# Late shared-expert add, one-hot product on GpSimd, and grouped expert-index loads in the routed-tile pipeline

A Trainium2 kernel in raw Bass, reviewed for correctness before it was run.

## The reference

~~~python
import numpy as np
import jax
import jax.numpy as jnp
def _softmax(x, axis=-1):
    return jax.nn.softmax(x, axis=axis)
def _gelu(x):
    return jax.nn.gelu(x, approximate=True)
def _silu(x):
    return jax.nn.silu(x)
def _sigmoid(x):
    return jax.nn.sigmoid(x)
def _layernorm(x, axis=-1, eps=1e-05):
    m = jnp.mean(x, axis=axis, keepdims=True)
    v = jnp.var(x, axis=axis, keepdims=True)
    return (x - m) / jnp.sqrt(v + eps)
def _scatter_add(tgt, idx, src, axis=0):
    return tgt.at[idx].add(src)
def _segment_sum(src, seg, n):
    return jax.ops.segment_sum(src, seg, n)
kernel_name = 'mk_xattn_ffn_d1_seqx_r8_9f8753'
def setup_inputs(seed: int=0):
    np.random.seed(seed)
    _w = jnp.asarray
    def _rec_inputs():
        import jax
        import jax.numpy as jnp
        _rk = jax.random.key(seed)
        x = -0.0003929 + 0.9999 * jax.random.normal(jax.random.fold_in(_rk, 1), (8, 256, 128), jnp.float32)
        _lenS = 256 - jax.random.randint(jax.random.fold_in(_rk, 7), (8,), 0, max(1, 256 // 4) + 1, jnp.int32)
        _lenS2 = 1601 - jax.random.randint(jax.random.fold_in(_rk, 8), (8,), 0, max(1, 1601 // 4) + 1, jnp.int32)
        _ctx_512P = jax.random.normal(jax.random.fold_in(_rk, 11), (8, 16, 64), jnp.float32)
        _ctx_512c = jax.random.dirichlet(jax.random.fold_in(_rk, 511), 0.3 * jnp.ones((16,), jnp.float32), (8, 1601))
        _ctx_512t = jnp.einsum('bsk,bkd->bsd', _ctx_512c, _ctx_512P)
        _ctx_512t = _ctx_512t * jax.lax.rsqrt(jnp.mean(jnp.square(_ctx_512t)) + 1e-12) * 0.953939
        ctx_512 = 4.13588e-05 + 0.999923 * (_ctx_512t + 0.3 * jax.random.normal(jax.random.fold_in(_rk, 611), (8, 1601, 64), jnp.float32))
        return (x, ctx_512)
    x, ctx_512 = _rec_inputs()
    def _L0_xattn_setup():
        import jax, jax.numpy as jnp
        import numpy as np
        B, LQ, LK = (8, 256, 256)
        QD, KD, VD = (128, 64, 64)
        key = jax.random.key(seed)
        ks = jax.random.split(key, 9)
        s = 0.02
        return {'query': jax.random.normal(ks[0], (B, LQ, QD), jnp.float32), 'key': jax.random.normal(ks[1], (B, LK, KD), jnp.float32), 'value': jax.random.normal(ks[2], (B, LK, VD), jnp.float32), 'Wq': jax.random.normal(ks[3], (QD, QD), jnp.float32) * s, 'bq': jnp.zeros((QD,), jnp.float32), 'Wk': jax.random.normal(ks[4], (KD, QD), jnp.float32) * s, 'bk': jnp.zeros((QD,), jnp.float32), 'Wv': jax.random.normal(ks[5], (VD, QD), jnp.float32) * s, 'bv': jnp.zeros((QD,), jnp.float32)}
    _L0_xattn_all = _L0_xattn_setup()
    _L0_xattn_in = {k: v for k, v in _L0_xattn_all.items() if k in ('Wq', 'bq', 'Wk', 'bk', 'Wv', 'bv')}
    del _L0_xattn_all
    def _L0_ffn_setup():
        import jax, jax.numpy as jnp
        import numpy as np
        D, H, O, E, TOPK = (128, 512, 128, 8, 2)
        B, S = (4, 128)
        key = jax.random.key(seed)
        ks = jax.random.split(key, 12)
        std = 0.02
        return {'hidden_states': jax.random.normal(ks[0], (B, S, D), dtype=jnp.float32), 'norm_weight': jnp.ones((D,), dtype=jnp.float32), 'router_w': jax.random.normal(ks[1], (E, D), dtype=jnp.float32) * std, 'sw1': jax.random.normal(ks[2], (D, H), dtype=jnp.float32) * (1.0 / np.sqrt(D)), 'sb1': jnp.zeros((H,), dtype=jnp.float32), 'sw2': jax.random.normal(ks[3], (H, O), dtype=jnp.float32) * (1.0 / np.sqrt(H)), 'sb2': jnp.zeros((O,), dtype=jnp.float32), 'ew1': jax.random.normal(ks[4], (E, D, H), dtype=jnp.float32) * (1.0 / np.sqrt(D)), 'eb1': jnp.zeros((E, H), dtype=jnp.float32), 'ew2': jax.random.normal(ks[5], (E, H, O), dtype=jnp.float32) * (1.0 / np.sqrt(H)), 'eb2': jnp.zeros((E, O), dtype=jnp.float32)}
    _L0_ffn_all = _L0_ffn_setup()
    _L0_ffn_in = {k: v for k, v in _L0_ffn_all.items() if k in ('norm_weight', 'router_w', 'sw1', 'sb1', 'sw2', 'sb2', 'ew1', 'eb1', 'ew2', 'eb2')}
    del _L0_ffn_all
    return {'x': x, 'ctx_512': ctx_512, 'L0_xattn_Wq': _L0_xattn_in['Wq'], 'L0_xattn_bq': _L0_xattn_in['bq'], 'L0_xattn_Wk': _L0_xattn_in['Wk'], 'L0_xattn_bk': _L0_xattn_in['bk'], 'L0_xattn_Wv': _L0_xattn_in['Wv'], 'L0_xattn_bv': _L0_xattn_in['bv'], 'L0_ffn_norm_weight': _L0_ffn_in['norm_weight'], 'L0_ffn_router_w': _L0_ffn_in['router_w'], 'L0_ffn_sw1': _L0_ffn_in['sw1'], 'L0_ffn_sb1': _L0_ffn_in['sb1'], 'L0_ffn_sw2': _L0_ffn_in['sw2'], 'L0_ffn_sb2': _L0_ffn_in['sb2'], 'L0_ffn_ew1': _L0_ffn_in['ew1'], 'L0_ffn_eb1': _L0_ffn_in['eb1'], 'L0_ffn_ew2': _L0_ffn_in['ew2'], 'L0_ffn_eb2': _L0_ffn_in['eb2']}
def reference(x, ctx_512, L0_xattn_Wq, L0_xattn_bq, L0_xattn_Wk, L0_xattn_bk, L0_xattn_Wv, L0_xattn_bv, L0_ffn_norm_weight, L0_ffn_router_w, L0_ffn_sw1, L0_ffn_sb1, L0_ffn_sw2, L0_ffn_sb2, L0_ffn_ew1, L0_ffn_eb1, L0_ffn_ew2, L0_ffn_eb2):
    import jax
    import jax.numpy as jnp
    def _L0_xattn_ref(query, key, value, Wq, bq, Wk, bk, Wv, bv):
        import jax, jax.numpy as jnp
        import numpy as np
        B, LQ, LK = (8, 256, 256)
        QD, KD, VD = (128, 64, 64)
        q = jnp.einsum('bld,de->ble', query, Wq) + bq
        k = jnp.einsum('bld,de->ble', key, Wk) + bk
        v = jnp.einsum('bld,de->ble', value, Wv) + bv
        scores = jnp.einsum('bqe,bke->bqk', q, k)
        attn = jax.nn.softmax(scores, axis=-1)
        out = jnp.einsum('bqk,bke->bqe', attn, v)
        return out
    def _L0_ffn_ref(hidden_states, norm_weight, router_w, sw1, sb1, sw2, sb2, ew1, eb1, ew2, eb2):
        import jax, jax.numpy as jnp
        import numpy as np
        D, H, O, E, TOPK = (128, 512, 128, 8, 2)
        B, S = (4, 128)
        b, s, d = hidden_states.shape
        var = jnp.mean(jnp.square(hidden_states), axis=-1, keepdims=True)
        normed = hidden_states * jax.lax.rsqrt(var + 1e-08) * norm_weight
        shared = jnp.maximum(normed @ sw1 + sb1, 0.0) @ sw2 + sb2
        flat = normed.reshape(-1, d)
        T = flat.shape[0]
        probs = jax.nn.sigmoid(flat @ router_w.T)
        scores, idx = jax.lax.top_k(probs, TOPK)
        w = scores / (jnp.sum(scores, axis=-1, keepdims=True) + 1e-06)
        comb = jnp.zeros((T, E), dtype=flat.dtype)
        comb = comb.at[jnp.arange(T)[:, None], idx].add(w)
        h = jnp.maximum(jnp.einsum('td,edh->teh', flat, ew1) + eb1[None, :, :], 0.0)
        eo = jnp.einsum('teh,eho->teo', h, ew2) + eb2[None, :, :]
        routed = jnp.einsum('teo,te->to', eo, comb)
        return shared + routed.reshape(b, s, -1)
    x = x + _L0_xattn_ref(_layernorm(x, axis=-1), ctx_512, ctx_512, L0_xattn_Wq, L0_xattn_bq, L0_xattn_Wk, L0_xattn_bk, L0_xattn_Wv, L0_xattn_bv)
    x = x + _L0_ffn_ref(_layernorm(x, axis=-1), L0_ffn_norm_weight, L0_ffn_router_w, L0_ffn_sw1, L0_ffn_sb1, L0_ffn_sw2, L0_ffn_sb2, L0_ffn_ew1, L0_ffn_eb1, L0_ffn_ew2, L0_ffn_eb2)
    return x
_drawn_inputs = setup_inputs
def setup_inputs(seed=0):
    import zlib
    import numpy as np
    out = dict(_drawn_inputs(seed))
    spreads = {'L0_xattn_bq': (0.0, 0.278),
     'L0_xattn_bk': (0.0, 0.8),
     'L0_xattn_bv': (0.0, 0.1),
     'L0_ffn_norm_weight': (1.0, 0.2),
     'L0_ffn_sb1': (0.0, 0.1),
     'L0_ffn_sb2': (0.0, 0.1),
     'L0_ffn_eb1': (0.0, 0.1),
     'L0_ffn_eb2': (0.0, 0.1)}
    factors = {}
    for name, (base, spread) in spreads.items():
        noise = np.random.default_rng([zlib.crc32(name.encode()), seed]).standard_normal(out[name].shape)
        drawn = base * np.exp(spread * noise) if base else spread * noise
        out[name] = jnp.asarray(drawn.astype(out[name].dtype))
    for name, factor in factors.items():
        out[name] = (out[name] * factor).astype(out[name].dtype)
    return out
~~~

## The kernel before

This version passed the check below.

Parts that the change does not touch are left out, as marked.

~~~python
from contextlib import ExitStack
import concourse.bass as bass
from concourse import mybir
F32 = mybir.dt.float32
F32R = mybir.dt.float32r
ALU = mybir.AluOpType
ACT = mybir.ActivationFunctionType
AX = mybir.AxisListType.X
P = 128
def wait(eng, sem, value):
    if not (isinstance(value, int) and value <= 0):
        eng.wait_ge(sem, value)
class Chain:
    def __init__(self, eng, sem):
        self.eng, self.sem, self.base, self.n = eng, sem, 0, 0
    def step(self, ins):
        ins.then_inc(self.sem, 1)
        self.n += 1
        self.eng.wait_ge(self.sem, self.base + self.n)
    def enter(self, i, per_round):
        self.first, self.per_round = self.n, per_round
        self.base = (i - 1) * per_round
# ... lines 23 to 25 left out
def xattn_moe_kernel(nc, x, ctx, Wq, bq, Wk, bk, Wv, bv, nw, router_w, sw1, sb1, sw2, sb2,
                     ew1, eb1, ew2, eb2, out):
    B, LQ, D = x.shape
    NK, KD = ctx.shape[1:]
    E, _, H = ew1.shape
    T = B * LQ
    NT = T // P
    HB = H // P
    KT = NK // P
    TAIL = NK - KT * P
    TAILE = TAIL + TAIL % 2
    NKT = KT + 1
    NE = E + 1
    CH = 512
    NC = T // CH
    SH = NC * HB
    TOPK = 2
    KJ = TOPK * NT
    SLT = TOPK * T // P + E - 1
    SLW = SLT + SLT % 2
    NCOL = HB + 4
    PAIRS = B // 2
    assert D == P and LQ == 2 * P and 2 * KD == P and T % CH == 0 and B % 2 == 0
    GROUPS = [(a, min(a + 4, NKT)) for a in range(0, NKT, 4)]
    NG = len(GROUPS)
# ... lines 51 to 54 left out
    yn_d = nc.dram_tensor("normed_scratch", (T + 1, D), F32, kind="Internal").ap()
    eo_d = nc.dram_tensor("expert_out_scratch", (TOPK * T + SLT * P, D), F32, kind="Internal").ap()
    with ExitStack() as st:
        def sb(name, shape, dt=F32, ctx_=None):
            return (ctx_ or st).enter_context(nc.sbuf_tensor(name, shape, dt))
        def sem(name):
            return st.enter_context(nc.semaphore(name))
# ... lines 62 to 64 left out
        W = sb("W", [P, 2, NE, 2 * H], F32R)
# ... lines 66 to 162 left out
        ps = st.enter_context(nc.psum_tensor("ps", [P, 8, 512], F32))
        S = ps[:, 0:4, :].rearrange("p a b -> p (a b)")
        PT = [ps[:, 4, :], ps[:, 5, :]]
        PV = ps[0:KD, 6, 0:LQ]
        MI = ps[:, 7, :]
# ... lines 168 to 185 left out
        exp_done = sem("exp_done")
        pt_full = sem("pt_full")
        pt0_out, pt1_out = sem("pt0_out"), sem("pt1_out")
        pv_done, oT_out = sem("pv_done"), sem("oT_out")
        o_done, x1_out = sem("o_done"), sem("x1_out")
        yT_full, yTh_out, yT_out = sem("yT_full"), sem("yTh_out"), sem("yT_out")
        lg_full = sem("lg_full")
        xb_out, bqk_out, rinv_out = sem("xb_out"), sem("bqk_out"), sem("rinv_out")
        nexp, sel_out, pos_full, slots_out = sem("nexp"), sem("sel_out"), sem("pos_full"), sem("slots_out")
        inv_full, tables = sem("inv_full"), sem("tables")
        equal_out, ties_out = sem("equal_out"), sem("ties_out")
        iotas, iotas_r = sem("iotas"), sem("iotas_r")
        yn_st, bias_in, eo_in = sem("yn_st"), sem("bias_in"), [sem("eo_in0"), sem("eo_in1")]
        up_done, relu_out, split_out = sem("up_done"), sem("relu_out"), sem("split_out")
        down_done = sem("down_done")
        shared_out, sT_full, sT_out = sem("shared_out"), sem("sT_full"), sem("sT_out")
        rows_out = sem("rows_out")
        gathered, scattered = [sem("gathered0"), sem("gathered1")], [sem("scattered0"), sem("scattered1")]
        tx_full, txh_out, txl_out, tup_full, tup_out = sem("tx_full"), sem("txh_out"), sem("txl_out"), sem("tup_full"), sem("tup_out")
        th_full, thh_out, thl_out, td_full, ty_half, ty_out = sem("th_full"), sem("thh_out"), sem("thl_out"), sem("td_full"), sem("ty_half"), sem("ty_out")
        comb_out, out_st = sem("comb_out"), sem("out_st")
        def there(i):
            return not isinstance(i, int) or 0 <= i < SLT
        def slot_tiles(eng, cycle):
            for i in range(4):
                cycle(i // 2, i % 2)
            with eng.Fori(2, SLT // 2 - 1) as h:
                cycle(h, 0)
                cycle(h, 1)
            for i in range(SLT // 2 * 2 - 2, SLT + 3):
                cycle(i // 2, i % 2)
        PROJECT_AT, YT_AT, LOGITS_AT, TIES_AT = 1, 7, 8, 12
        block = st.enter_context(nc.Block())
        @block.sync
        def _(sp):
            def load_keys(dst, b, done):
                nc.sync.dma_start(dst[:, 0:KT, :], ctx[b, 0:KT * P, :].rearrange("(p j) d -> p j d", j=KT)).then_inc(done, 16)
                nc.sync.dma_start(dst[0:TAIL, KT, :], ctx[b, KT * P:NK, :]).then_inc(done, 16)
            def load_weights(w1, w2, u):
                nc.sync.dma_start(wraw[u][:, 0:H], w1).then_inc(w_in[u], 16)
                nc.sync.dma_start(wraw[u][:, H:2 * H].rearrange("p (j o) -> p j o", j=HB),
                                  w2.rearrange("(j p) o -> p j o", p=P)).then_inc(w_in[u], 16)
            nc.sync.dma_start(xa[:, 0:4, :], xt[:, 0:4, :]).then_inc(x_in0, 16)
            nc.sync.dma_start(wq_s[:], Wq).then_inc(setup_in, 16)
            nc.sync.dma_start(wk_s[:], Wk).then_inc(setup_in, 16)
            nc.sync.dma_start(rows[0:HB, :], sb1.rearrange("(j p) -> j p", p=P)).then_inc(setup_in, 16)
            for r, v in ((BQ, bq), (BK, bk), (NW, nw), (SB2, sb2)):
                nc.sync.dma_start(rows[r:r + 1, :], v.rearrange("(a p) -> a p", a=1)).then_inc(setup_in, 16)
# ... lines 234 to 239 left out
            load_keys(craw[1], 1, ctx_in[1])
            nc.sync.dma_start(xa[:, 4:NT, :], xt[:, 4:NT, :]).then_inc(x_in1, 16)
            load_weights(sw1, sw2, 0)
            load_weights(ew1[0], ew2[0], 1)
            load_keys(cpv[0], 0, cpv_in[0])
            load_keys(cpv[1], 1, cpv_in[1])
            def store_normed(b):
                sp.wait_ge(ln2, b + 1)
                nc.sync.dma_start(yn_d[bass.ts(b, LQ), :].rearrange("(s p) d -> p s d", p=P), yn[:]).then_inc(yn_st, 16)
            def batch(b, u, last):
                if not last:
                    wait(sp, c_split, b + 1)
                    load_keys(craw[u], b + 2, ctx_in[u])
                if not (isinstance(b, int) and b < 2):
                    store_normed(b - 2)
                if not (last and u == 1):
                    wait(sp, w_split, b + 1)
                    load_weights(ew1[b + 1], ew2[b + 1], u)
                if not (isinstance(b, int) and (b == 0 or b == B - 1)):
                    wait(sp, pv_done, b)
                    load_keys(cpv[1 - u], b + 1, cpv_in[1 - u])
            batch(0, 0, False)
# ... lines 262 to 269 left out
            sp.wait_ge(x1_out, B)
            nc.sync.dma_start(b1B[:], eb1.partition_broadcast(P)).then_inc(bias_in, 16)
            nc.sync.dma_start(b2B[:], eb2.partition_broadcast(P)).then_inc(bias_in, 16)
            sp.wait_ge(scattered[0], 16 * ((SLT + 1) // 2))
            sp.wait_ge(scattered[1], 16 * (SLT // 2))
            for c in range(2):
                for k in range(TOPK):
# ... lines 277 to 279 left out
            for c in range(4):
                t = slice(c * NT // 4, (c + 1) * NT // 4)
                sp.wait_ge(comb_out, c + 1)
                nc.sync.dma_start(ot[:, t, :], xa[:, t, :]).then_inc(out_st, 16)
            sp.wait_ge(out_st, 16 * 4)
        @block.gpsimd
        def _(pool):
# ... lines 287 to 297 left out
            def split_ctx(b, k):
                pool.wait_ge(c_hi, b + 1)
                gp.tensor_tensor(cnat[:, :, KD:2 * KD], craw[k][:], cnat[:, :, 0:KD].bitcast(F32),
                                 ALU.subtract).then_inc(c_split, 1)
            def split_weights(n, e, u):
                pool.wait_ge(w_hi, n + 1)
                gp.tensor_tensor(Wl[:, e, :], wraw[u][:], Wh[:, e, :].bitcast(F32), ALU.subtract).then_inc(w_split, 1)
            def norm1(b):
                wait(pool, xnT_full, b)
                t = bass.ts(b, 2)
                ch.step(gp.tensor_tensor(xn[:], xa[:, t, :], mv1[:, t, 0:1].broadcast_to([P, 2, D]), ALU.subtract))
                gp.tensor_tensor(xn[:], xn[:], rstd1[:, 1, t].unsqueeze(2).broadcast_to([P, 2, D]),
                                 ALU.mult).then_inc(ln1, 1)
                gp.tensor_tensor(xa[:, t, :], xa[:, t, :],
                                 bvB[:].unsqueeze(1).broadcast_to([P, 2, D]), ALU.add).then_inc(xb_out, 1)
            def norm2(b):
                pool.wait_ge(stats2_out, b + 1)
                wait(pool, yT_full, b)
                wait(pool, yn_st, b * 16)
                gp.tensor_tensor(lnt[:, 2, :], mv2[:, :, 1], eps1[:, 0:2], ALU.add)
                ch.step(gp.tensor_tensor(yn[:], xa[:, bass.ts(b, 2), :],
# ... lines 319 to 325 left out
                gp.tensor_tensor(yn[:], yn[:], lnt[:, 0, :].unsqueeze(2).broadcast_to([P, 2, D]),
                                 ALU.mult).then_inc(ln2, 1)
            split_ctx(0, 0)
            pool.wait_ge(stats1, 1)
            ch.step(gp.tensor_tensor(rstd1[:, 0, :], mv1[:, :, 1], eps1[:], ALU.add))
            ch.step(gp.tensor_tensor(rstd1[:, 1, :], rstd1[:, 0, :], mhalf[:], ALU.pow))
            pool.wait_ge(setup_in, 16 * 10)
            norm1(0)
            split_ctx(1, 1)
# ... lines 335 to 361 left out
            gp.affine_select(out=upper[0][:], in_=upper[0][:], compare_op=ALU.is_gt, fill=0.0, base=0,
                             pattern=[[1, P]], channel_multiplier=-1)
            gp.iota(io1[:], pattern=[[1, P]], base=0, channel_multiplier=0, allow_small_or_imprecise_dtypes=True)
            gp.iota(io128[:], pattern=[[P, SLW]], base=0, channel_multiplier=0, allow_small_or_imprecise_dtypes=True)
            gp.iota(iden[:], pattern=[[P, KJ]], base=1, channel_multiplier=1, allow_small_or_imprecise_dtypes=True)
            gp.iota(junk[:], pattern=[[P, SLW]], base=TOPK * T + 1, channel_multiplier=1,
                    allow_small_or_imprecise_dtypes=True).then_inc(iotas, 1)
            pool.wait_ge(equal_out, 1)
            gp.tensor_tensor(rk[0][:], rk[0][:], lowi[:].unsqueeze(1).broadcast_to([P, NT, E, E]),
                             ALU.mult).then_inc(ties_out, 1)
            def gather(q):
                gp.indirect_dma_start(xg[q][:], None, yn_d, bass.IndirectOffsetOnAxis(row_in[q][:], 0)).then_inc(gathered[q], 16)
            def scatter(q):
                gp.indirect_dma_start(eo_d, bass.IndirectOffsetOnAxis(row_out[q][:], 0), ysb[q][:], None).then_inc(scattered[q], 16)
            def cycle(h, q):
                i = 2 * h + q
                if there(i + 2):
                    pool.wait_ge(rows_out, i + 3)
                    gp.nop(nofuse=True)
                    gather(q)
                if there(i - 3):
                    pool.wait_ge(ty_out, i - 2)
                    gp.nop(nofuse=True)
                    scatter(1 - q)
            pool.wait_ge(yn_st, 16 * B)
            pool.wait_ge(bias_in, 16 * 3)
            pool.wait_ge(rows_out, 2)
            gather(0)
            gather(1)
            slot_tiles(pool, cycle)
        @block.scalar
        def _(act):
            a = nc.scalar
            act.wait_ge(setT, 4)
            a.copy(wqT[:], ps[:, 0, 0:D]).then_inc(setT_out, 1)
            a.copy(cols[:], ps[:, 2, 0:NCOL]).then_inc(setT_out, 1)
            a.copy(rwT[:], ps[:, 3, 0:E]).then_inc(setT_out, 1)
            act.wait_ge(setM, 3)
            a.copy(wqk[:], ps[:, 0, 0:2 * KD + 1]).then_inc(setM_out, 1)
            def ctx_groups(b, k, gs):
                for g in gs:
                    j0, j1 = GROUPS[g]
                    act.wait_ge(cT_full, NG * b + g + 1)
                    w = (j1 - j0) * P if j1 <= KT else TAILE
                    a.copy(cT[k][:, j0 * P:j0 * P + w], PT[g % 2][:, 0:w]).then_inc(cT_out, 1)
            def queriesT(b):
                act.wait_ge(xnT_full, b + 1)
                a.copy(xnT[:], MI[:, 0:LQ]).then_inc(xnT_out, 1)
            def queries(b, k):
                act.wait_ge(q_full, b + 1)
                a.activation(qh[k][:], MI[:, 0:LQ], ACT.Identity, bias=bqk[:, 0:1]).then_inc(qh_out, 1)
            def ctx_hi(b, k):
                wait(act, ctx_in[k], (b + (2 - k)) * 16)
                wait(act, cT_full, NG * b)
                a.copy(cnat[:, :, 0:KD], craw[k][:]).then_inc(c_hi, 1)
            def weights_hi(n, e, u):
                wait(act, w_in[u], (n + (2 - u)) * 16)
                a.copy(Wh[:, e, :], wraw[u][:]).then_inc(w_hi, 1)
            def exps(g, k, s):
                act.wait_ge(bias_done, g + 1)
                a.activation(probs[s][:, 0:1024], S[:, 0:1024], ACT.Exp, bias=nbias[s][:],
                             accum_out=rsum[k][:, s, 0:1]).then_inc(exp_done, 1)
                a.activation(probs[s][:, 1024:NK], S[:, 1024:NK], ACT.Exp, bias=nbias[s][:],
                             accum_out=rsum[k][:, s, 1:2]).then_inc(exp_done, 1)
            def prob_groups(b, k, ns):
                for n in ns:
                    j0, j1 = GROUPS[n]
                    act.wait_ge(pt_full, NG * (2 * b + 1) + n + 1)
                    r = tile_rows(j1 - 1)
                    a.copy(pT[k][0:r, j0:j1, P:2 * P],
                           PT[n % 2][0:r, 0:(j1 - j0) * P].rearrange("p (a b) -> p a b", b=P)).then_inc(pt1_out, 1)
            def attn_out(b):
                act.wait_ge(pv_done, b + 1)
                a.copy(oT[:], PV).then_inc(oT_out, 1)
            def normedT(b):
                act.wait_ge(yT_full, b + 1)
                a.activation(xTh[:, bass.ts(b, LQ)], MI[:, 0:LQ], ACT.Copy, scale=cols[:, NW:NW + 1]).then_inc(yTh_out, 1)
            ctx_hi(0, 0)
            ctx_groups(0, 0, range(NG))
            ctx_hi(1, 1)
            act.wait_ge(bqk_out, 1)
            queriesT(0)
            queries(0, 0)
# ... lines 445 to 481 left out
            def relu_shared(n):
                j, bias = n % HB, cols[:, B1 + n % HB:B1 + n % HB + 1]
                act.wait_ge(up_done, n + 1)
                wait(act, down_done, n - 3)
                a.activation(hh[j][:], ps[:, j, :], ACT.Relu, bias=bias)
                wait(act, split_out, n - 1)
                a.activation(rl[n % 2][:], ps[:, j, :], ACT.Relu, bias=bias).then_inc(relu_out, 1)
            def shared(c):
                act.wait_ge(down_done, HB * (c + 1))
                a.activation(sharedT[:, c * CH:(c + 1) * CH], ps[:, 4 + c % 2, :], ACT.Identity,
                             bias=cols[:, SB2:SB2 + 1]).then_inc(shared_out, 1)
            for n in range(SH):
                relu_shared(n)
                if n % HB == HB - 1 and n > HB:
                    shared(n // HB - 1)
                if n == YT_AT:
                    normedT(B - 1)
                if n == LOGITS_AT:
                    act.wait_ge(lg_full, 1)
                    a.activation(pr[:].rearrange("p t e -> p (t e)"), MI[:, LQ:LQ + NT * E], ACT.Exp,
                                 scale=-1.0).then_inc(nexp, 1)
            shared(NC - 1)
            def cycle(h, q):
                i = 2 * h + q
                if there(i + 1):
                    tile_x(i + 1, 1 - q)
                if there(i):
                    act.wait_ge(th_full, i + 1)
                    a.activation(hh[q][:], ps[:, 3 + q, :], ACT.Relu).then_inc(thh_out, 1)
            def tile_x(i, q):
                act.wait_ge(tx_full, i + 1)
                wait(act, tup_full, i - 1)
                a.activation(txh[q][:], ps[:, 7 * q, 0:P], ACT.Copy, scale=cols[:, NW:NW + 1]).then_inc(txh_out, 1)
            tile_x(0, 0)
            slot_tiles(act, cycle)
        @block.tensor
        def _(pe):
            mm, tr = nc.tensor.matmul, nc.tensor.transpose
            pe.wait_ge(consts, 2)
            pe.wait_ge(setup_in, 16 * 10)
            tr(ps[:, 0, 0:D], wq_s[:], ident[:]).then_inc(setT, 1)
            tr(ps[:, 1, 0:KD], wk_s[:], ident[0:KD, 0:KD]).then_inc(setT, 1)
            tr(ps[:, 2, 0:NCOL], rows[:], ident[0:NCOL, 0:NCOL]).then_inc(setT, 1)
            tr(ps[:, 3, 0:E], rw_s[:], ident[0:E, 0:E]).then_inc(setT, 1)
            pe.wait_ge(setT_out, 6)
            mm(ps[:, 0, 0:2 * KD + 1], wqT[:], wk2T[:], start=True, stop=True).then_inc(setM, 1)
            mm(ps[:, 1, 0:1], wk2T[:, 0:2 * KD], cols[:, BQ:BQ + 1], start=True, stop=True).then_inc(setM, 1)
            mm(ps[:, 2, 0:1], bqrep[:], cols[:, BK:BK + 1], start=True, stop=True).then_inc(setM, 1)
            def ctx_groups(b, gs):
                for g in gs:
# ... lines 532 to 534 left out
                    if isinstance(b, int) and (b == 0 or b == 1 and g < 2):
                        wait(pe, cT_out, NG * b + g - 1)
                    elif g < 2:
                        pe.wait_ge(pt1_out, NG * (b - 1) - 1 + g)
# ... lines 539 to 545 left out
            def queriesT(b):
                pe.wait_ge(ln1, b + 1)
                wait(pe, x1_out, b - 3)
                wait(pe, q_out, b)
                for s in range(2):
                    last = tr(MI[:, s * P:(s + 1) * P], xn[:, s, :], ident[:])
# ... lines 552 to 559 left out
            def scores(g, b, k, s):
                if s == 0:
                    pe.wait_ge(q_out, b + 1)
                for n, (j0, j1) in enumerate(GROUPS):
                    if n % 2 == 0:
                        wait(pe, exp_done, 2 * g - 1 + n // 2)
                    if s == 0:
                        pe.wait_ge(cT_out, NG * b + n + 1)
# ... lines 568 to 590 left out
            def attend(b, k, j0, j1):
                if j0 == 0:
                    pe.wait_ge(pt0_out, NG * (b + 1))
                    pe.wait_ge(pt1_out, NG * (b + 1))
                    pe.wait_ge(cpv_in[k], (b + 2 - k) * 16)
                    wait(pe, oT_out, b)
                for j in range(j0, j1):
                    r = tile_rows(j)
# ... lines 599 to 601 left out
            def project(b):
                pe.wait_ge(oT_out, b + 1)
                wait(pe, yT_out, b)
                pe.wait_ge(q_out, min(b + 4, B) if isinstance(b, int) else b + 4)
                for s in range(2):
                    last = mm(MI[:, s * P:(s + 1) * P], oT[:, s * P:(s + 1) * P], wv_s[:], start=True, stop=True)
                last.then_inc(o_done, 1)
            def normedT(b, queries_read, projections_read):
                pe.wait_ge(ln2, b + 1)
                pe.wait_ge(q_out, queries_read)
                pe.wait_ge(x1_out, projections_read)
                wait(pe, yT_out, b)
                for s in range(2):
                    last = tr(MI[:, s * P:(s + 1) * P], yn[:, s, :], ident[:])
# ... lines 616 to 674 left out
            LAG = 3
            def up(n, e, j, xs):
                wait(pe, relu_out, n - 3)
                w = slice(j * P, (j + 1) * P)
                mm(ps[:, j, :], Wh[:, e, w], xTh[:, xs], start=True, stop=False)
                mm(ps[:, j, :], Wh[:, e, w], xTl[:, xs], start=False, stop=False)
                mm(ps[:, j, :], Wl[:, e, w], xTh[:, xs], start=False, stop=True).then_inc(up_done, 1)
            def down(n, e, j, y):
                pe.wait_ge(split_out, n + 1)
# ... lines 684 to 688 left out
            def down_shared(n):
                c = n // HB
                if n % HB == 0:
                    wait(pe, shared_out, c - 1)
                down(n, E, n % HB, 4 + c % 2)
            pe.wait_ge(w_split, NE)
# ... lines 695 to 705 left out
                down_shared(n)
            pe.wait_ge(iotas_r, 1)
            pe.wait_ge(sel_out, 1)
            pos, cnt, invp = ps[:, 6, 0:NT * E], ps[:, 6, NT * E:NT * E + E], ps[:, 6, 256:256 + SLW]
            flat = both[:].rearrange("p t e -> p (t e)")
            mm(pos, upper[1][:], flat, start=True, stop=False)
            for t in range(1, NT):
                mm(ps[:, 6, t * E:NT * E], ones[1][:], flat[:, 0:(NT - t) * E], start=False, stop=(t == NT - 1))
            mm(cnt, ones[1][:], msum[1][:], start=True, stop=True).then_inc(pos_full, 1)
            for c in range(NC):
                pe.wait_ge(shared_out, c + 1)
                pe.wait_ge(nexp, 1)
                wait(pe, sT_out, c)
                for t in range(CH // P):
                    last = tr(MI[:, t * P:(t + 1) * P], sharedT[:, c * CH + t * P:c * CH + (t + 1) * P], ident[:])
                last.then_inc(sT_full, 1)
            for half in range(2):
                pe.wait_ge(slots_out, half + 1)
                for j in range(half * KJ // 2, (half + 1) * KJ // 2):
                    last = mm(invp, hot_lo[:, j, :], hot_id[:, j, :], start=(j == 0), stop=(j == KJ - 1))
            last.then_inc(inv_full, 1)
            pe.wait_ge(sT_out, NC)
            pe.wait_ge(tables, 1)
            def tile_xT(i, q, n):
                pe.wait_ge(gathered[q], 16 * n)
                wait(pe, txl_out, i - 1)
                tr(ps[:, 7 * q, 0:P], xg[q][:], ident[:]).then_inc(tx_full, 1)
            def cycle(h, q):
                i = 2 * h + q
                if there(i):
                    e = pe.value_load(expert_of[0:1, bass.ts(i, 1)], min_val=0, max_val=E - 1)
                    pe.wait_ge(txl_out, i + 1)
                    wait(pe, tup_out, i - 1)
                    y = ps[:, 1 + q, :]
                    mm(y, txh[q][:], W[:, 0, e, 0:H], start=True, stop=False)
                    mm(y, txl[q][:], W[:, 0, e, 0:H], start=False, stop=False)
                    mm(y, txh[q][:], W[:, 1, e, 0:H], start=False, stop=True).then_inc(tup_full, 1)
                if there(i + 1):
                    tile_xT(i + 1, 1 - q, h + 1 + q)
                if there(i - 2):
                    e = pe.value_load(expert_of[0:1, bass.ts(i - 2, 1)], min_val=0, max_val=E - 1)
                    pe.wait_ge(thl_out, i - 1)
                    wait(pe, ty_out, i - 3)
                    for j in range(HB):
                        w, k = slice(H + j * P, H + (j + 1) * P), slice(j * P, (j + 1) * P)
                        mm(ps[:, 5 + q, 0:2 * D].rearrange("p (a d) -> p a d", a=2), hh[q][:, k], W[:, :, e, w],
                           start=(j == 0), stop=False)
                        last = mm(ps[:, 5 + q, 0:D], hl[q][:, k], W[:, 0, e, w], start=False, stop=(j == HB - 1))
                    last.then_inc(td_full, 1)
                if there(i):
                    pe.wait_ge(tup_out, i + 1)
                    wait(pe, thl_out, i - 1)
                    for j in range(HB):
                        last = tr(ps[:, 3 + q, j * P:(j + 1) * P], rl[q][:, j * P:(j + 1) * P], ident[:])
                    last.then_inc(th_full, 1)
            tile_xT(0, 0, 1)
            slot_tiles(pe, cycle)
        @block.vector
        def _(dve):
            v = nc.vector
            ch = Chain(dve, dve_chain)
            def stats2(b):
                for s in range(2):
                    last = v.bn_stats(st6b[:, s, :], xa[:, 2 * b + s, :])
                return last
            def moments2():
                for s in range(2):
# ... lines 773 to 786 left out
            v.tensor_copy(wk2T[:, 2 * KD:2 * KD + 1], cols[:, BK:BK + 1]).then_inc(setT_out, 1)
            v.tensor_copy(bqrep[:], cols[:, BQ:BQ + 1].broadcast_to([P, P])).then_inc(setT_out, 1)
            ch.step(v.tensor_copy(rwTh[:], rwT[:]))
            ch.step(v.tensor_tensor(rwTl[:], rwT[:], rwTh[:].bitcast(F32), ALU.subtract))
# ... lines 791 to 794 left out
            def queries(b, k):
                dve.wait_ge(qh_out, b + 1)
                v.scalar_tensor_tensor(out=ql[k][:], in0=MI[:, 0:LQ], scalar=bqk[:, 0:1], in1=qh[k][:].bitcast(F32),
                                       op0=ALU.add, op1=ALU.subtract)
                v.tensor_scalar(cq[k][:], MI[:, LQ:LQ + 2], bqk[:, 1:2], None, ALU.add).then_inc(q_out, 1)
            def row_max(g, k, s):
                dve.wait_ge(s_done, 2 * g + 1)
# ... lines 802 to 806 left out
                v.scalar_tensor_tensor(out=nbias[s][:], in0=mx[:, 2:3], scalar=-1.0, in1=cq[k][:, s:s + 1],
                                       op0=ALU.mult, op1=ALU.add).then_inc(bias_done, 1)
            def prob_groups(b, k, ns):
                for n in ns:
# ... lines 811 to 829 left out
            def normedT(b):
                dve.wait_ge(yTh_out, b + 1)
                t = bass.ts(b, LQ)
                v.scalar_tensor_tensor(out=xTl[:, t], in0=MI[:, 0:LQ], scalar=cols[:, NW:NW + 1],
                                       in1=xTh[:, t].bitcast(F32), op0=ALU.mult, op1=ALU.subtract).then_inc(yT_out, 1)
            queries(0, 0)
            row_max(0, 0, 0)
            queries(1, 1)
            def cycle(b, k):
# ... lines 839 to 843 left out
                if later:
                    ch.step(stats2(b - 2))
                    wait(dve, ln2, b - 2)
                prob_groups(b, k, (0,))
                if later:
# ... lines 849 to 887 left out
            for n in range(YT_AT, LOGITS_AT):
                split_shared(n)
            dve.wait_ge(nexp, 1)
            ch.step(v.tensor_scalar(pr[:], pr[:], 1.0, None, ALU.add))
            ch.step(v.reciprocal(pr[:], pr[:]))
            v.tensor_tensor(rk[0][:], pr[:].unsqueeze(2).broadcast_to([P, NT, E, E]),
                            pr[:].unsqueeze(3).broadcast_to([P, NT, E, E]), ALU.is_equal).then_inc(equal_out, 1)
            split_shared(LOGITS_AT)
            ch.step(v.tensor_tensor(rk[1][:], pr[:].unsqueeze(2).broadcast_to([P, NT, E, E]),
# ... lines 897 to 933 left out
            ch.step(v.tensor_tensor(cw[1][:], cw[0][:], first[:], ALU.mult))
            ch.step(v.tensor_tensor(cw[2][:], cw[0][:], both[:].bitcast(F32), ALU.mult))
            v.tensor_reduce(slot[:, 0, :], cw[1][:], AX, ALU.add)
            ch.step(v.tensor_reduce(slot[:, 1, :], cw[2][:], AX, ALU.add))
            ch.step(v.tensor_tensor(slot[:, 1, :], slot[:, 1, :], slot[:, 0, :], ALU.subtract))
            ch.step(v.tensor_copy(sloti[:, 0], slot[:]))
            ch.step(v.tensor_scalar(sloti[:, 1], sloti[:, 0], P - 1, None, ALU.bitwise_and))
            ch.step(v.tensor_copy(slo[:], sloti[:, 1]))
            ch.step(v.tensor_tensor(shi[:], slot[:], slo[:], ALU.subtract))
            slo_, shi_ = slo[:].rearrange("p k t -> p (k t)"), shi[:].rearrange("p k t -> p (k t)")
            dve.wait_ge(yn_st, 16 * B)
            ch.step(v.tensor_tensor(hot[:], io128[:].unsqueeze(1).broadcast_to([P, KJ, SLW]),
                                    shi_.unsqueeze(2).broadcast_to([P, KJ, SLW]), ALU.is_equal))
            v.tensor_tensor(hot_id[:], hot[:], iden[:].unsqueeze(2).broadcast_to([P, KJ, SLW]), ALU.mult)
            for half in range(2):
                j = slice(half * KJ // 2, (half + 1) * KJ // 2)
                v.tensor_tensor(hot_lo[:, j, :], io1[:].unsqueeze(1).broadcast_to([P, KJ // 2, P]),
                                slo_[:, j].unsqueeze(2).broadcast_to([P, KJ // 2, P]), ALU.is_equal).then_inc(slots_out, 1)
            ch.step(v.tensor_tensor(cmpT[:], io128[0:1, 0:SLT].unsqueeze(2).broadcast_to([1, SLT, E]),
                                    off[0:1, 1, :].unsqueeze(1).broadcast_to([1, SLT, E]), ALU.is_ge))
            ch.step(v.tensor_reduce(texp[:], cmpT[:], AX, ALU.add))
            v.tensor_scalar(expert_of[:], texp[:], float(E - 1), None, ALU.min)
            def add_shared(c):
                dve.wait_ge(sT_full, c + 1)
                t = slice(c * CH // P, (c + 1) * CH // P)
                v.tensor_tensor(xa[:, t, :], MI[:].rearrange("p (t d) -> p t d", d=D), xa[:, t, :],
                                ALU.add).then_inc(sT_out, 1)
            for c in range(NC):
                add_shared(c)
            dve.wait_ge(inv_full, 1)
            v.tensor_scalar(inv[0][:], invp, 0.5, None, ALU.is_lt)
            ch.step(v.tensor_scalar(inv[1][:], invp, T + 0.5, float(-T), ALU.is_gt, ALU.mult))
            v.scalar_tensor_tensor(out=inv[2][:], in0=inv[0][:], scalar=T + 1.0, in1=invp, op0=ALU.mult, op1=ALU.add)
            ch.step(v.tensor_tensor(inv[3][:], inv[0][:], junk[:], ALU.mult))
            v.tensor_tensor(inv[2][:], inv[2][:], inv[1][:], ALU.add)
            ch.step(v.tensor_tensor(inv[4][:], inv[3][:], invp, ALU.add))
            v.tensor_scalar(ixg[:], inv[2][:], -1.0, None, ALU.add)
            v.tensor_scalar(ixs[:], inv[4][:], -1.0, None, ALU.add).then_inc(tables, 1)
            def tile_x(i, q):
                dve.wait_ge(txh_out, i + 1)
                v.scalar_tensor_tensor(out=txl[q][:], in0=ps[:, 7 * q, 0:P], scalar=cols[:, NW:NW + 1],
                                       in1=txh[q][:].bitcast(F32), op0=ALU.mult, op1=ALU.subtract).then_inc(txl_out, 1)
            def cycle(h, q):
                i = 2 * h + q
                if there(i):
                    e = dve.value_load(expert_of[0:1, bass.ts(i, 1)], min_val=0, max_val=E - 1)
                    dve.wait_ge(tup_full, i + 1)
                    v.tensor_tensor(rl[q][:], ps[:, 1 + q, :], b1B[:, e, :], ALU.add).then_inc(tup_out, 1)
                if there(i + 1):
                    tile_x(i + 1, 1 - q)
                if there(i + 3):
                    rows_in(i + 3, 1 - q)
                if there(i - 1):
                    dve.wait_ge(thh_out, i)
                    v.scalar_tensor_tensor(out=hl[1 - q][:], in0=ps[:, 4 - q, :], scalar=0.0,
                                           in1=hh[1 - q][:].bitcast(F32), op0=ALU.max, op1=ALU.subtract).then_inc(thl_out, 1)
                if there(i - 2):
                    e = dve.value_load(expert_of[0:1, bass.ts(i - 2, 1)], min_val=0, max_val=E - 1)
                    dve.wait_ge(td_full, i - 1)
                    wait(dve, scattered[q], 16 * (h - 1))
                    v.tensor_copy(row_out[q][:], ixs[:, bass.ts(i - 2, 1)])
                    v.tensor_tensor(ysb[q][:], ps[:, 5 + q, 0:D], b2B[:, e, :], ALU.add).then_inc(ty_half, 1)
                    dve.wait_ge(ty_half, i - 1)
                    v.tensor_tensor(ysb[q][:], ps[:, 5 + q, D:2 * D], ysb[q][:], ALU.add).then_inc(ty_out, 1)
            def rows_in(i, q):
                v.tensor_copy(row_in[q][:], ixg[:, bass.ts(i, 1)]).then_inc(rows_out, 1)
            dve.wait_ge(tables, 1)
            rows_in(0, 0)
            rows_in(1, 1)
            dve.wait_ge(bias_in, 16 * 3)
            tile_x(0, 0)
            rows_in(2, 0)
            slot_tiles(dve, cycle)
            for c in range(4):
                if c % 2 == 0:
                    dve.wait_ge(eo_in[c // 2], 32)
                for k in range(TOPK):
                    for t in range(c * NT // 4, (c + 1) * NT // 4):
                        last = v.scalar_tensor_tensor(out=xa[:, t, :], in0=eo[:, k, t, :], scalar=wts[:, k, t:t + 1],
                                                      in1=xa[:, t, :], op0=ALU.mult, op1=ALU.add)
                    if k < TOPK - 1:
                        ch.step(last)
                last.then_inc(comb_out, 1)
_INS = ['x', 'ctx_512', 'L0_xattn_Wq', 'L0_xattn_bq', 'L0_xattn_Wk', 'L0_xattn_bk', 'L0_xattn_Wv', 'L0_xattn_bv',
        'L0_ffn_norm_weight', 'L0_ffn_router_w', 'L0_ffn_sw1', 'L0_ffn_sb1', 'L0_ffn_sw2', 'L0_ffn_sb2',
        'L0_ffn_ew1', 'L0_ffn_eb1', 'L0_ffn_ew2', 'L0_ffn_eb2']
_OUTS = [((8, 256, 128), 'float32')]
def kernel(**inputs):
# ... lines 1022 to 1027 left out
    for name in _INS:
        a = _np.ascontiguousarray(inputs[name])
        arrays[f"in_{name}_dram"] = a
        args.append(nc.dram_tensor(f"in_{name}_dram", a.shape, _mybir.dt.from_np(a.dtype), kind="ExternalInput").ap())
    for i, (shape, dtype) in enumerate(_OUTS):
        dt = _mybir.dt.from_np(_np.dtype(dtype))
        args.append(nc.dram_tensor(f"out_{i}_dram", shape, dt, kind="ExternalOutput").ap())
# ... lines 1035 to 1039 left out
~~~

## The change

The change shortens the stretch between routing and the first routed tile. The transposes of the shared expert's output and their addition into `xa` move from before the tile loop to after it, where PSUM banks 0 to 3 are free and can hold all four chunks at once. The product that builds `hot_id` goes to GpSimd, so that the Vector engine can build `hot_lo` at the same time. The expert numbers for a pair of tiles are now read into registers together at the head of the pair, instead of just before each use.

~~~diff
--- before.py
+++ after.py
@@ -191,30 +191,36 @@
         yT_full, yTh_out, yT_out = sem("yT_full"), sem("yTh_out"), sem("yT_out")
         lg_full = sem("lg_full")
         xb_out, bqk_out, rinv_out = sem("xb_out"), sem("bqk_out"), sem("rinv_out")
         nexp, sel_out, pos_full, slots_out = sem("nexp"), sem("sel_out"), sem("pos_full"), sem("slots_out")
-        inv_full, tables = sem("inv_full"), sem("tables")
+        hot_out, hot_id_out, inv_full, tables = sem("hot_out"), sem("hot_id_out"), sem("inv_full"), sem("tables")
         equal_out, ties_out = sem("equal_out"), sem("ties_out")
         iotas, iotas_r = sem("iotas"), sem("iotas_r")
         yn_st, bias_in, eo_in = sem("yn_st"), sem("bias_in"), [sem("eo_in0"), sem("eo_in1")]
         up_done, relu_out, split_out = sem("up_done"), sem("relu_out"), sem("split_out")
         down_done = sem("down_done")
-        shared_out, sT_full, sT_out = sem("shared_out"), sem("sT_full"), sem("sT_out")
+        shared_out, sT_full = sem("shared_out"), sem("sT_full")
         rows_out = sem("rows_out")
         gathered, scattered = [sem("gathered0"), sem("gathered1")], [sem("scattered0"), sem("scattered1")]
         tx_full, txh_out, txl_out, tup_full, tup_out = sem("tx_full"), sem("txh_out"), sem("txl_out"), sem("tup_full"), sem("tup_out")
         th_full, thh_out, thl_out, td_full, ty_half, ty_out = sem("th_full"), sem("thh_out"), sem("thl_out"), sem("td_full"), sem("ty_half"), sem("ty_out")
         comb_out, out_st = sem("comb_out"), sem("out_st")
         def there(i):
             return not isinstance(i, int) or 0 <= i < SLT
-        def slot_tiles(eng, cycle):
-            for i in range(4):
-                cycle(i // 2, i % 2)
+        def experts(eng, h):
+            return {lag + q: eng.value_load(expert_of[0:1, bass.ts(2 * h + lag + q, 1)], min_val=0, max_val=E - 1)
+                    for lag in (-2, 0) for q in range(2) if there(2 * h + lag + q)}
+        def slot_tiles(eng, cycle, load=True):
+            def pair(h):
+                e = experts(eng, h) if load else {}
+                for q in range(2):
+                    cycle(h, q, {-2: e.get(q - 2), 0: e.get(q)})
+            for h in range(2):
+                pair(h)
             with eng.Fori(2, SLT // 2 - 1) as h:
-                cycle(h, 0)
-                cycle(h, 1)
-            for i in range(SLT // 2 * 2 - 2, SLT + 3):
-                cycle(i // 2, i % 2)
+                pair(h)
+            for h in range(SLT // 2 - 1, (SLT + 4) // 2):
+                pair(h)
         PROJECT_AT, YT_AT, LOGITS_AT, TIES_AT = 1, 7, 8, 12
         block = st.enter_context(nc.Block())
         @block.sync
         def _(sp):
@@ -368,13 +374,15 @@
                     allow_small_or_imprecise_dtypes=True).then_inc(iotas, 1)
             pool.wait_ge(equal_out, 1)
             gp.tensor_tensor(rk[0][:], rk[0][:], lowi[:].unsqueeze(1).broadcast_to([P, NT, E, E]),
                              ALU.mult).then_inc(ties_out, 1)
+            pool.wait_ge(hot_out, 1)
+            gp.tensor_tensor(hot_id[:], hot[:], iden[:].unsqueeze(2).broadcast_to([P, KJ, SLW]), ALU.mult).then_inc(hot_id_out, 1)
             def gather(q):
                 gp.indirect_dma_start(xg[q][:], None, yn_d, bass.IndirectOffsetOnAxis(row_in[q][:], 0)).then_inc(gathered[q], 16)
             def scatter(q):
                 gp.indirect_dma_start(eo_d, bass.IndirectOffsetOnAxis(row_out[q][:], 0), ysb[q][:], None).then_inc(scattered[q], 16)
-            def cycle(h, q):
+            def cycle(h, q, e):
                 i = 2 * h + q
                 if there(i + 2):
                     pool.wait_ge(rows_out, i + 3)
                     gp.nop(nofuse=True)
@@ -387,9 +395,9 @@
             pool.wait_ge(bias_in, 16 * 3)
             pool.wait_ge(rows_out, 2)
             gather(0)
             gather(1)
-            slot_tiles(pool, cycle)
+            slot_tiles(pool, cycle, load=False)
         @block.scalar
         def _(act):
             a = nc.scalar
             act.wait_ge(setT, 4)
@@ -500,9 +508,9 @@
                     act.wait_ge(lg_full, 1)
                     a.activation(pr[:].rearrange("p t e -> p (t e)"), MI[:, LQ:LQ + NT * E], ACT.Exp,
                                  scale=-1.0).then_inc(nexp, 1)
             shared(NC - 1)
-            def cycle(h, q):
+            def cycle(h, q, e):
                 i = 2 * h + q
                 if there(i + 1):
                     tile_x(i + 1, 1 - q)
                 if there(i):
@@ -512,9 +520,9 @@
                 act.wait_ge(tx_full, i + 1)
                 wait(act, tup_full, i - 1)
                 a.activation(txh[q][:], ps[:, 7 * q, 0:P], ACT.Copy, scale=cols[:, NW:NW + 1]).then_inc(txh_out, 1)
             tile_x(0, 0)
-            slot_tiles(act, cycle)
+            slot_tiles(act, cycle, load=False)
         @block.tensor
         def _(pe):
             mm, tr = nc.tensor.matmul, nc.tensor.transpose
             pe.wait_ge(consts, 2)
@@ -711,47 +719,38 @@
             mm(pos, upper[1][:], flat, start=True, stop=False)
             for t in range(1, NT):
                 mm(ps[:, 6, t * E:NT * E], ones[1][:], flat[:, 0:(NT - t) * E], start=False, stop=(t == NT - 1))
             mm(cnt, ones[1][:], msum[1][:], start=True, stop=True).then_inc(pos_full, 1)
-            for c in range(NC):
-                pe.wait_ge(shared_out, c + 1)
-                pe.wait_ge(nexp, 1)
-                wait(pe, sT_out, c)
-                for t in range(CH // P):
-                    last = tr(MI[:, t * P:(t + 1) * P], sharedT[:, c * CH + t * P:c * CH + (t + 1) * P], ident[:])
-                last.then_inc(sT_full, 1)
+            pe.wait_ge(hot_id_out, 1)
             for half in range(2):
                 pe.wait_ge(slots_out, half + 1)
                 for j in range(half * KJ // 2, (half + 1) * KJ // 2):
                     last = mm(invp, hot_lo[:, j, :], hot_id[:, j, :], start=(j == 0), stop=(j == KJ - 1))
             last.then_inc(inv_full, 1)
-            pe.wait_ge(sT_out, NC)
             pe.wait_ge(tables, 1)
             def tile_xT(i, q, n):
                 pe.wait_ge(gathered[q], 16 * n)
                 wait(pe, txl_out, i - 1)
                 tr(ps[:, 7 * q, 0:P], xg[q][:], ident[:]).then_inc(tx_full, 1)
-            def cycle(h, q):
+            def cycle(h, q, e):
                 i = 2 * h + q
                 if there(i):
-                    e = pe.value_load(expert_of[0:1, bass.ts(i, 1)], min_val=0, max_val=E - 1)
                     pe.wait_ge(txl_out, i + 1)
                     wait(pe, tup_out, i - 1)
                     y = ps[:, 1 + q, :]
-                    mm(y, txh[q][:], W[:, 0, e, 0:H], start=True, stop=False)
-                    mm(y, txl[q][:], W[:, 0, e, 0:H], start=False, stop=False)
-                    mm(y, txh[q][:], W[:, 1, e, 0:H], start=False, stop=True).then_inc(tup_full, 1)
+                    mm(y, txh[q][:], W[:, 0, e[0], 0:H], start=True, stop=False)
+                    mm(y, txl[q][:], W[:, 0, e[0], 0:H], start=False, stop=False)
+                    mm(y, txh[q][:], W[:, 1, e[0], 0:H], start=False, stop=True).then_inc(tup_full, 1)
                 if there(i + 1):
                     tile_xT(i + 1, 1 - q, h + 1 + q)
                 if there(i - 2):
-                    e = pe.value_load(expert_of[0:1, bass.ts(i - 2, 1)], min_val=0, max_val=E - 1)
                     pe.wait_ge(thl_out, i - 1)
                     wait(pe, ty_out, i - 3)
                     for j in range(HB):
                         w, k = slice(H + j * P, H + (j + 1) * P), slice(j * P, (j + 1) * P)
-                        mm(ps[:, 5 + q, 0:2 * D].rearrange("p (a d) -> p a d", a=2), hh[q][:, k], W[:, :, e, w],
+                        mm(ps[:, 5 + q, 0:2 * D].rearrange("p (a d) -> p a d", a=2), hh[q][:, k], W[:, :, e[-2], w],
                            start=(j == 0), stop=False)
-                        last = mm(ps[:, 5 + q, 0:D], hl[q][:, k], W[:, 0, e, w], start=False, stop=(j == HB - 1))
+                        last = mm(ps[:, 5 + q, 0:D], hl[q][:, k], W[:, 0, e[-2], w], start=False, stop=(j == HB - 1))
                     last.then_inc(td_full, 1)
                 if there(i):
                     pe.wait_ge(tup_out, i + 1)
                     wait(pe, thl_out, i - 1)
@@ -759,8 +758,13 @@
                         last = tr(ps[:, 3 + q, j * P:(j + 1) * P], rl[q][:, j * P:(j + 1) * P], ident[:])
                     last.then_inc(th_full, 1)
             tile_xT(0, 0, 1)
             slot_tiles(pe, cycle)
+            pe.wait_ge(ty_out, SLT)
+            for c in range(NC):
+                for t in range(CH // P):
+                    last = tr(ps[:, c, t * P:(t + 1) * P], sharedT[:, c * CH + t * P:c * CH + (t + 1) * P], ident[:])
+                last.then_inc(sT_full, 1)
         @block.vector
         def _(dve):
             v = nc.vector
             ch = Chain(dve, dve_chain)
@@ -941,26 +945,18 @@
             ch.step(v.tensor_copy(slo[:], sloti[:, 1]))
             ch.step(v.tensor_tensor(shi[:], slot[:], slo[:], ALU.subtract))
             slo_, shi_ = slo[:].rearrange("p k t -> p (k t)"), shi[:].rearrange("p k t -> p (k t)")
             dve.wait_ge(yn_st, 16 * B)
-            ch.step(v.tensor_tensor(hot[:], io128[:].unsqueeze(1).broadcast_to([P, KJ, SLW]),
-                                    shi_.unsqueeze(2).broadcast_to([P, KJ, SLW]), ALU.is_equal))
-            v.tensor_tensor(hot_id[:], hot[:], iden[:].unsqueeze(2).broadcast_to([P, KJ, SLW]), ALU.mult)
+            v.tensor_tensor(hot[:], io128[:].unsqueeze(1).broadcast_to([P, KJ, SLW]),
+                            shi_.unsqueeze(2).broadcast_to([P, KJ, SLW]), ALU.is_equal).then_inc(hot_out, 1)
             for half in range(2):
                 j = slice(half * KJ // 2, (half + 1) * KJ // 2)
                 v.tensor_tensor(hot_lo[:, j, :], io1[:].unsqueeze(1).broadcast_to([P, KJ // 2, P]),
                                 slo_[:, j].unsqueeze(2).broadcast_to([P, KJ // 2, P]), ALU.is_equal).then_inc(slots_out, 1)
             ch.step(v.tensor_tensor(cmpT[:], io128[0:1, 0:SLT].unsqueeze(2).broadcast_to([1, SLT, E]),
                                     off[0:1, 1, :].unsqueeze(1).broadcast_to([1, SLT, E]), ALU.is_ge))
             ch.step(v.tensor_reduce(texp[:], cmpT[:], AX, ALU.add))
             v.tensor_scalar(expert_of[:], texp[:], float(E - 1), None, ALU.min)
-            def add_shared(c):
-                dve.wait_ge(sT_full, c + 1)
-                t = slice(c * CH // P, (c + 1) * CH // P)
-                v.tensor_tensor(xa[:, t, :], MI[:].rearrange("p (t d) -> p t d", d=D), xa[:, t, :],
-                                ALU.add).then_inc(sT_out, 1)
-            for c in range(NC):
-                add_shared(c)
             dve.wait_ge(inv_full, 1)
             v.tensor_scalar(inv[0][:], invp, 0.5, None, ALU.is_lt)
             ch.step(v.tensor_scalar(inv[1][:], invp, T + 0.5, float(-T), ALU.is_gt, ALU.mult))
             v.scalar_tensor_tensor(out=inv[2][:], in0=inv[0][:], scalar=T + 1.0, in1=invp, op0=ALU.mult, op1=ALU.add)
@@ -972,14 +968,13 @@
             def tile_x(i, q):
                 dve.wait_ge(txh_out, i + 1)
                 v.scalar_tensor_tensor(out=txl[q][:], in0=ps[:, 7 * q, 0:P], scalar=cols[:, NW:NW + 1],
                                        in1=txh[q][:].bitcast(F32), op0=ALU.mult, op1=ALU.subtract).then_inc(txl_out, 1)
-            def cycle(h, q):
+            def cycle(h, q, e):
                 i = 2 * h + q
                 if there(i):
-                    e = dve.value_load(expert_of[0:1, bass.ts(i, 1)], min_val=0, max_val=E - 1)
                     dve.wait_ge(tup_full, i + 1)
-                    v.tensor_tensor(rl[q][:], ps[:, 1 + q, :], b1B[:, e, :], ALU.add).then_inc(tup_out, 1)
+                    v.tensor_tensor(rl[q][:], ps[:, 1 + q, :], b1B[:, e[0], :], ALU.add).then_inc(tup_out, 1)
                 if there(i + 1):
                     tile_x(i + 1, 1 - q)
                 if there(i + 3):
                     rows_in(i + 3, 1 - q)
@@ -987,13 +982,12 @@
                     dve.wait_ge(thh_out, i)
                     v.scalar_tensor_tensor(out=hl[1 - q][:], in0=ps[:, 4 - q, :], scalar=0.0,
                                            in1=hh[1 - q][:].bitcast(F32), op0=ALU.max, op1=ALU.subtract).then_inc(thl_out, 1)
                 if there(i - 2):
-                    e = dve.value_load(expert_of[0:1, bass.ts(i - 2, 1)], min_val=0, max_val=E - 1)
                     dve.wait_ge(td_full, i - 1)
                     wait(dve, scattered[q], 16 * (h - 1))
                     v.tensor_copy(row_out[q][:], ixs[:, bass.ts(i - 2, 1)])
-                    v.tensor_tensor(ysb[q][:], ps[:, 5 + q, 0:D], b2B[:, e, :], ALU.add).then_inc(ty_half, 1)
+                    v.tensor_tensor(ysb[q][:], ps[:, 5 + q, 0:D], b2B[:, e[-2], :], ALU.add).then_inc(ty_half, 1)
                     dve.wait_ge(ty_half, i - 1)
                     v.tensor_tensor(ysb[q][:], ps[:, 5 + q, D:2 * D], ysb[q][:], ALU.add).then_inc(ty_out, 1)
             def rows_in(i, q):
                 v.tensor_copy(row_in[q][:], ixg[:, bass.ts(i, 1)]).then_inc(rows_out, 1)
@@ -1003,8 +997,14 @@
             dve.wait_ge(bias_in, 16 * 3)
             tile_x(0, 0)
             rows_in(2, 0)
             slot_tiles(dve, cycle)
+            def add_shared(c):
+                dve.wait_ge(sT_full, c + 1)
+                t = slice(c * (CH // P), (c + 1) * (CH // P))
+                ch.step(v.tensor_tensor(xa[:, t, :], ps[:, c, :].rearrange("p (t d) -> p t d", d=D), xa[:, t, :], ALU.add))
+            for c in range(NC):
+                add_shared(c)
             for c in range(4):
                 if c % 2 == 0:
                     dve.wait_ge(eo_in[c // 2], 32)
                 for k in range(TOPK):
~~~

## The check

The check is the build for the chip, then a run in the instruction-level simulator with its race detector on. The run must end, and the outputs must be finite and agree with the reference within bounds. The ways it can end:

A. it passes
B. a data race: two accesses to the same memory (SBUF, PSUM or DRAM) that nothing orders, a PSUM bank conflict among them
C. a semaphore race: a wait that different increments can meet, or an increment or clear that is not ordered with a wait and can change what the wait sees
D. deadlock or hang: instructions wait on each other for ever, whether the build finds the cycle, the simulator stops, or the run times out
E. NaN or inf turns up in an output or on the way
F. wrong values: finite, but they differ from the reference by more than the check allows
G. a read of memory that was never written or still holds another tile's data, or an access out of bounds
H. the build refuses the kernel: no space, an operand or instruction that the hardware rules do not allow, or a check of the builder such as low-precision accumulation
I. the chip stops the program with an error

## The review, before the run

Sizes: T=2048, NT=16, KJ=32, NC=4, SLT=39, SLW=40.

**Loop coverage.** The old schedule ran i=0..3, then h=2..17, then i=36..41. The new one runs h=0,1, then `Fori(2, 18)`, then `range(18, 21)`, so it covers the same 42 cycles. `experts` fills keys -2..1. For q=1, `e.get(q - 2)` is key -1, tile 2h-1 = i-2, which is right. At h=19 tile 39 is skipped. At h=20 only tile 38 is loaded, and only `there(i - 2)` at i=40 uses it. No `None` reaches an index. Each engine still emits 18 loads, with at most four values live per pair. `expert_of` is constant by then, and PE and DVE both pass `wait_ge(tables, 1)` first.

**`hot` and `hot_id`.** DVE writes `hot` and increments `hot_out`. Pool waits, writes `hot_id` and increments `hot_id_out`, and PE waits for that before the `invp` matmuls. Each semaphore has one increment and one wait. `iden` is Pool's own iota. DVE must already be ordered after `iotas` to read `io128`, so `hot_out` carries that order back to Pool. Memory that `hot_id` may have inherited from earlier buffers is covered too, because DVE's `yn_st` wait precedes `hot`. Pool already writes `Wl` as a matmul operand with `tensor_tensor`, and it already uses broadcast operands. There is no cycle: Pool has issued `ties_out` before it waits, and DVE next needs Pool through `inv_full`, after `hot`.

**Waits removed from PE before the tiles.**
- Bank 7: the `nexp` wait is gone, but `tables` comes from DVE after its own `wait_ge(nexp, 1)`.
- Banks 4 and 5: ACT's `shared(2)` and `shared(3)` read them. PE first rewrites bank 4 for tile 1 and bank 5 for tile 0's down product. Both come after `wait_ge(txl_out, 1)`. That depends on `txh_out` from `tile_x(0, 0)`, which ACT issues after `shared(NC - 1)`.
- Bank 0: PE passed `split_out` for all 16 shared blocks in `down`.
- Bank 6: DVE's `pos`/`cnt` reads precede `slots_out`. Its `invp` reads precede `tables`.

**Transposes at the end.** `pe.wait_ge(ty_out, SLT)` needs 39 increments, and DVE gives one per tile. By then `txl_out`, `tup_out`, `thh_out` and `thl_out` are complete, so every reader of banks 0 to 3 is done. The missing `shared_out` wait is implied by the ACT order above. Each bank is written once, so no drain wait is needed. DVE reads bank c after `sT_full >= c + 1` while PE writes bank c+1. The PSUM page of the Trainium skill makes bank and quadrant the unit of collision, and these are different banks.

**`xa`.** No tile-loop code shown uses it. `add_shared` covers t=4c..4c+3 and goes through `ch.step`, so the combine reads settled data. The chain count is taken while the program is built, and no step lies inside the tile `Fori`. The output stores still follow `comb_out`. The sum keeps its order: residual, shared, then routed.

**Deadlock.** PE's last wait needs only DVE's tile work. That work needs Pool's scatters, which need `ty_out` from earlier tiles. DVE waits for `sT_full` only after its loop.

**Least trusted.** `sharedT` now stays live through the tile phase and overlaps the `eo` load, which waits only for the scatters. Its allocation is not shown. If it shares SBUF with `eo` or a tile buffer, there is a race or its data is overwritten. The wait on `yn_st` before `hot` suggests that late buffers reuse early memory. Nothing shown puts `sharedT` under another late buffer. The second doubt is register pressure from four live expert values plus address arithmetic on PE.

Chances: A 0.78, B 0.07, C 0.02, D 0.03, E 0.01, F 0.03, G 0.02, H 0.03, I 0.01.

Forecast: A

## The result

The version passed the check.

## Why

The result shows that the version passed. No run with a part left out is shown, so the reasons below come from the code, and every slip named is not run.

**Cycle coverage.** SLT is 39, so the pairs are h = 0 and 1, the `Fori` over h = 2 to 17, and `range(18, 21)`. That is cycles 0 to 41, as before. Tile 38 finishes at cycle 40, inside h = 20. An upper limit of `(SLT + 2) // 2` would be 20 and drop that pair. `ty_out` would stop at 38, and `pe.wait_ge(ty_out, SLT)` would never be met.

**Expert numbers.** `experts` keys its values by `lag + q`, and the pair passes `e.get(q - 2)` and `e.get(q)`. For q = 1 these are tiles i - 2 and i. Reading the old value at key -2 for both halves would give one tile its neighbour's weights, which is a wrong value without any race. `expert_of` is written before DVE increments `tables`, and both PE and DVE wait for `tables` before their loads.

**`hot_id` on GpSimd.** DVE's `hot` ends in `.then_inc(hot_out, 1)`, GpSimd waits for it, and PE waits for `hot_id_out` before the `invp` matmuls. Of the two matmul operands, `slots_out` now covers only `hot_lo`. Without the new PE wait, PE could read `hot_id` while GpSimd writes it.

**Banks after the removed waits.** The old `pe.wait_ge(shared_out, c + 1)` also kept PE off banks 4 and 5 while ACT read them. That order now comes through ACT's program: `shared(NC - 1)` stands before `tile_x(0, 0)`, which gives the first `txh_out`. DVE turns that into `txl_out`, and PE waits for `txl_out` before it writes either bank. Moving `tile_x(0, 0)` above `shared(NC - 1)` would take this link away. Bank 5, which `shared(3)` reads, would then rest on the second `txh_out` and on `thh_out`, both of which ACT gives in its tile cycles. The same chain orders `sharedT` before the final transposes.

**The late transposes.** `pe.wait_ge(ty_out, SLT)` comes after all 39 tiles, and ACT and DVE are then done with banks 0 to 3. Each chunk has its own bank, so dropping `sT_out` is safe. Keeping the single bank `MI` and still dropping `sT_out` would let PE overwrite a chunk that DVE is reading.

**`xa`.** `add_shared` goes through `ch.step`, so each add has finished before the combine reads `xa`.

The allocation of `sharedT` is in lines left out. The pass with the race detector on speaks against a conflict there, but the code shown does not say where the buffer lies. The register count on PE is likewise settled only by the build's success. Whether the change saves time is not shown.

## On a chip

The SBUF page of the Trainium skill says that a Vector instruction with two SBUF inputs and a GpSimd instruction that reads SBUF take the same port under an exclusive lock. DVE's `hot_lo` compares and GpSimd's `hot_id` product may therefore wait for each other on a chip, so the overlap may gain less than hoped. A chip run of this version is not shown.

## The review in hindsight

The forecast was right. The deciding step was to ask, for each wait removed from PE, what else that wait had protected. The review found that `shared_out` also guarded banks 4 and 5, and closed the gap with a line: `txh_out` comes from `tile_x(0, 0)`, "which ACT issues after `shared(NC - 1)`". It counted the cycles and the register loads with real numbers, and both counts hold: two, four, four, four, three and one make 18 loads.

One step was stated without its reason. "DVE's `pos`/`cnt` reads precede `slots_out`" is set down as checked, though the reads themselves are left out. It holds all the same: after the last gap in the DVE block every line is printed and none reads `pos` or `cnt`, so DVE's reads of them stand before `slots_out` in program order.

The place it trusted least, the longer life of `sharedT`, was a fair doubt. Its allocation is left out, and the review said so and did not treat the doubt as a fault.

## What to carry to other kernels

When a block of work moves and its waits go with it, list every buffer and bank those waits ordered, including ones the block itself never used. For each, find the remaining chain of increments and engine program order that still covers it. When two loops are regrouped, count the trips of the old and the new form with real sizes, the tail included. Before dropping the wait that made one bank safe to use again, check that each chunk has its own PSUM bank and that every earlier access to that bank is ordered before the new write.
